# A change to a kernel

A Trainium2 kernel in Tile. Each change is traced through the code before it is run; then its result is given, and at the end why.

## The inputs

From the reference program:

~~~python
kernel_name = 'mk_conv_attn_hybrid_d2_conv_nchw256_b1f00c'
~~~

The reference program's inputs, by name, type and shape:

~~~text
x: float32 [4, 256, 64, 64]
L0_conv_w_in: float32 [256, 256]
L0_conv_w_out: float32 [256, 256]
L0_conv_w_gate: float32 [256, 256]
L0_conv_b_gate: float32 [256]
L0_conv_ln_g: float32 [256]
L0_conv_ln_b: float32 [256]
L0_conv_m_in_w: float32 [1024, 256]
L0_conv_m_conv_w: float32 [512, 4]
L0_conv_m_conv_b: float32 [512]
L0_conv_m_xproj_w: float32 [48, 512]
L0_conv_m_dt_w: float32 [512, 16]
L0_conv_m_dt_b: float32 [512]
L0_conv_m_Alog: float32 [512, 16]
L0_conv_m_D: float32 [512]
L0_conv_m_out_w: float32 [256, 512]
L1_attn_W_in: float32 [1160, 256]
L1_attn_conv_w: float32 [640, 4]
L1_attn_conv_b: float32 [640]
L1_attn_dt_bias: float32 [8]
L1_attn_A_log: float32 [8]
L1_attn_Dp: float32 [8]
L1_attn_gnorm_w: float32 [512]
L1_attn_norm_w: float32 [256]
L1_attn_W_out: float32 [256, 512]
L1_ffn_gate_w: float32 [256, 8]
L1_ffn_gate_b: float32 [8]
L1_ffn_w1: float32 [8, 256, 1024]
L1_ffn_b1: float32 [8, 1024]
L1_ffn_w2: float32 [8, 1024, 256]
L1_ffn_b2: float32 [8, 256]
~~~

## The kernel

This version passes the check below. Parts that the changes do not touch are left out, as marked.

~~~python
from contextlib import ExitStack
import concourse.bass as bass
import concourse.tile as tile
from concourse import mybir
from concourse.masks import make_identity
from concourse._compat import with_exitstack
F32 = mybir.dt.float32
U32 = mybir.dt.uint32
AF = mybir.ActivationFunctionType
ALU = mybir.AluOpType
AX = mybir.AxisListType
PSUM = bass.MemoryType.PSUM
DRAM = bass.MemoryType.DRAM
P = 128
T = 256
Q = 128
NS = T // Q
C = 256
DI = 512
KC = C // P
KD = DI // P
NST = 16
DTR = 16
NH = 8
HD = 64
N2 = 64
TAPS = 4
G = 1
DTK = 32
NE = 8
FF = 1024
KF = FF // P
ROW = C + 1
@with_exitstack
def tile_conv_attn_hybrid(ctx: ExitStack, tc: tile.TileContext, a: dict, out: bass.AP, cap: int, st: int):
    nc = tc.nc
    mm = nc.tensor.matmul
    act = nc.scalar.activation
    tt = nc.vector.tensor_tensor
    ts = nc.vector.tensor_scalar
    x = a["x"]
    NB, _, L = x.shape
    NCH = L // T
    NT = NB * L
    NSLOT = NE * cap
    names = iter(range(10**9))
    def nm(s):
        return f"{s}_{next(names)}"
    const = ctx.enter_context(tc.tile_pool(name="const", bufs=1))
    dram1 = ctx.enter_context(tc.tile_pool(name="dram1", bufs=1, space=DRAM))
    t2_d = dram1.tile([NB, C, L], F32, name="t2_d")
    buf_d = dram1.tile([NSLOT, ROW], F32, name="buf_d")
    ans_d = dram1.tile([NSLOT + 1, C], F32, name="ans_d")
    ident = const.tile([P, P], F32, name="ident")
    make_identity(nc, ident)
    dest_all = const.tile([P, NT // P], U32, name="dest_all")
    def column(value):
        t = const.tile([P, 1], F32, name=nm("col"), tag=nm("col"))
        nc.vector.memset(t, value)
        return t
    one_c = column(1.0)
    eps5_c = column(1e-5)
    EPS = 1.1920928955078125e-07
    epsb_c = column(EPS * 1e-5)
    def mixers(es):
        wp = es.enter_context(tc.tile_pool(name="weights", bufs=1))
        dram2 = es.enter_context(tc.tile_pool(name="dram2", bufs=3, space=DRAM))
        wk = es.enter_context(tc.tile_pool(name="work", bufs=1))
        pw = es.enter_context(tc.tile_pool(name="pw", bufs=6, space=PSUM))
        py_p = es.enter_context(tc.tile_pool(name="py", bufs=1, space=PSUM))
        def load(name, eng=nc.sync):
            src = a[name]
            t = wp.tile(list(src.shape), F32, name=f"w_{name}", tag=f"w_{name}")
            eng.dma_start(t, src)
            return t
        def work(shape, tag, bufs=1):
            return wk.tile(shape, F32, name=nm(tag), tag=tag, bufs=bufs)
        def bank():
            return pw.tile([P, 512], F32, name=nm("bank"), tag="w")
        def two(t):
            return t.rearrange("p (m l) -> p m l", m=2)
        def load_x(b, c):
            xin = work([P, KC, T], "xin", 3)
            nc.sync.dma_start(xin, x[b].rearrange("(k p) l -> p k l", p=P)[:, :, c * T : (c + 1) * T])
            return xin
        first_x = load_x(0, 0)
# ... lines 87 to 96 left out
        dt_one = load("dt_one")
        neg_a0 = load("m_Alog")
        m_d = load("m_D")
        m_out = load("m_out_w")
# ... lines 101 to 103 left out
        s_in = load("W_in", nc.scalar)
        s_cw = load("conv_w", nc.scalar)
        s_cb = load("conv_b", nc.scalar)
        s_cwbc = load("conv_w_bc", nc.scalar)
        s_cbbc = load("conv_b_bc", nc.scalar)
# ... lines 109 to 118 left out
        for k in range(KC):
            ts(s_in[:, k], s_in[:, k], s_nw[:, k : k + 1], None, ALU.mult)
        for k in range(KD):
            ts(s_out[:, k], s_out[:, k], s_gn[:, k : k + 1], None, ALU.mult)
        def filled(value, shape, name):
            t = wp.tile(shape, F32, name=name, tag=name)
            nc.gpsimd.memset(t, value)
            return t
        mean_c = filled(1.0 / C, [P, P], "mean_c")
        mean_d = filled(1.0 / DI, [P, P], "mean_d")
        ones = filled(1.0, [P, P], "ones")
        def mask(name, base, cm, step):
            t = wp.tile([P, P], F32, name=name, tag=name)
            nc.gpsimd.affine_select(
                out=t, in_=ones, pattern=[[step, P]], compare_op=ALU.is_ge, fill=0.0, base=base, channel_multiplier=cm
            )
            return t
        upto = mask("upto", 0, -1, 1)
        before = mask("before", -1, -1, 1)
        after = mask("after", -1, 1, -1)
        def diagonal(scales, name):
            rows, n = scales.shape
            t = wp.tile([rows, n, rows], F32, name=name, tag=name)
            for i in range(n):
                nc.gpsimd.tensor_scalar(t[:, i], ident[:rows, :rows], scales[:, i : i + 1], None, ALU.mult)
            return t
        diag_d0 = diagonal(m_d, "diag_d0")
        diag_m = diagonal(m_cw.rearrange("p j k -> p (j k)"), "diag_m")
        diag_d1 = diagonal(s_d, "diag_d1")
        diag_x = diagonal(s_cw.rearrange("p j k -> p (j k)"), "diag_x")
        diag_bc = diagonal(s_cwbc.rearrange("p j k -> p (j k)"), "diag_bc")
        pt_s = pw.tile([P, 512], F32, name="setup_t", tag="w")
        w_nat = wk.tile([P, KC, C], F32, name="w_nat", tag="sq", bufs=1)
        for m in range(KC):
            for k in range(KC):
                nc.tensor.transpose(
                    pt_s[:, (m * KC + k) * P : (m * KC + k + 1) * P], w_in[:, k, m * P : (m + 1) * P], ident
                )
        nc.scalar.copy(w_nat, pt_s.rearrange("p (m l) -> p m l", m=KC))
        pt_s = pw.tile([P, 512], F32, name="setup_g", tag="w")
        for k in range(KC):
            for m in range(KC):
# ... lines 161 to 166 left out
                )
        nc.scalar.copy(w_gate, pt_s.rearrange("p (k g) -> p k g", k=KC))
        w_cen = wp.tile([P, KC, C], F32, name="w_cen", tag="w_cen")
        w_mean = wp.tile([P, KC], F32, name="w_mean", tag="w_mean")
        for k in range(KC):
            nc.vector.tensor_reduce(w_mean[:, k : k + 1], w_in[:, k], AX.X, ALU.add)
        ts(w_mean, w_mean, -1.0 / C, None, ALU.mult)
        for k in range(KC):
            ts(w_cen[:, k], w_in[:, k], w_mean[:, k : k + 1], None, ALU.add)
        w_res = w_in
        for k in range(KC):
            blk = w_res[:, k, k * P : (k + 1) * P]
            tt(blk, blk, ident, ALU.add)
        m_inb = wp.tile([P, 2 * KD], F32, name="m_inb", tag="m_inb")
        pt_s = pw.tile([P, 512], F32, name="setup_b", tag="w")
# ... lines 182 to 187 left out
        rank = wp.tile([P, NE], F32, name="rank", tag="rank")
        nc.gpsimd.iota(rank, pattern=[[-1, NE]], base=NE, channel_multiplier=0, allow_small_or_imprecise_dtypes=True)
        base_slot = wp.tile([P, NE], F32, name="base_slot", tag="base_slot")
# ... lines 191 to 193 left out
        seen = wp.tile([P, NE], F32, name="seen", tag="seen")
        nc.gpsimd.memset(seen, 0.0)
        zrow = 1
        zeros = wp.tile([P, zrow * ROW], F32, name="zeros", tag="zeros")
        nc.gpsimd.memset(zeros, 0.0)
        def clear_rows():
            for r in range(0, NSLOT, P * zrow):
                k = min(zrow, (NSLOT - r) // P)
                nc.scalar.dma_start(
                    buf_d[r : r + P * k, :].rearrange("(p k) w -> p (k w)", p=P), zeros[:, : k * ROW]
                )
            nc.scalar.dma_start(ans_d[NSLOT : NSLOT + 1, :], zeros[0:1, :C])
        SETS = "natural_log_exp_and_others"
        nc.scalar.preload_act_table_set(SETS)
        def silus(*tiles):
            for t in tiles:
                tc.keep_in_program_order(act(t, t, AF.Silu))
            return tc.keep_in_program_order(nc.scalar.preload_act_table_set(SETS))
        def inv_sqrt(dst, src, eps, scale=1.0):
            act(dst, src, AF.Ln, bias=eps, scale=scale)
            act(dst, dst, AF.Exp, scale=-0.5)
        def mean_square(src, mean, nk):
            sq = work([P, nk, T], "sq") if nk == KC else big()
            act(sq, src, AF.Square)
            pv = bank()
            for k in range(nk):
                mm(pv[:, :T], mean, sq[:, k], start=k == 0, stop=k == nk - 1)
            return pv[:, :T]
        def centred(src):
            pm = bank()
            for k in range(KC):
                mm(pm[:, :T], mean_c, src[:, k], start=k == 0, stop=k == KC - 1)
            xc = work([P, KC, T], "xc", 2)
            tt(xc, src, pm[:, None, :T].to_broadcast([P, KC, T]), ALU.subtract)
            return xc, mean_square(xc, mean_c, KC)
        def over_channels(t):
            return t[:, None, :].to_broadcast([P, KC, T])
        def halo(raw, tag, first):
            if first:
                nc.gpsimd.memset(raw[:, :, : TAPS - 1], 0.0)
            else:
                nc.gpsimd.tensor_copy(raw[:, :, : TAPS - 1], carry[tag])
        def keep(raw, tag):
            tail = work([raw.shape[0], raw.shape[1], TAPS - 1], f"tail_{tag}", 2)
            nc.gpsimd.tensor_copy(tail, raw[:, :, T:])
            carry[tag] = tail
        def big(pattern="p (j l) -> p j l", **dims):
            return work([P, KD * T], "big", 4).rearrange(pattern, **(dims or {"l": T}))
        carry = {}
        da_bufs = []
        for i in range(2):
            t = wp.tile([P, KD, T + 1], F32, name=f"da{i}", tag=f"da{i}")
            nc.gpsimd.memset(t[:, :, 0:1], 0.0)
            da_bufs.append(t)
        da_turn = [0]
        class Chunk:
            pass
        def front0(k_):
            first = k_.c == 0
            xin = k_.xin
            pc = two(bank())
            for m in range(KC):
                for k in range(KC):
                    mm(pc[:, m], w_cen[:, k, m * P : (m + 1) * P], xin[:, k], start=k == 0, stop=k == KC - 1)
            pv = mean_square(pc, mean_c, KC)
            k_.pre0 = pre0 = work([P, KC + 2 * KD, T], "pre0", 2)
            pg = two(bank())
            for m in range(KC):
                for k in range(KC):
                    mm(pg[:, m], w_gate[:, k, m * P : (m + 1) * P], xin[:, k], start=k == 0, stop=k == KC - 1)
            yield
            rstd = work([P, T], "rstd")
            inv_sqrt(rstd, pv, eps5_c)
            t = work([P, KC, T], "t")
            tt(t, pc, over_channels(rstd), ALU.mult)
            for k in range(KC):
                act(pre0[:, k], pg[:, k], AF.Identity, bias=b_gate[:, k : k + 1])
            yield
            raw = work([P, KD, TAPS - 1 + T], "raw0")
            halo(raw, "raw0", first)
            for half in range(2):
                for mp in range(2):
                    pi = two(bank())
# ... lines 277 to 294 left out
        def mid0(k_, loaded):
            xs = k_.pre0[:, KC + KD :]
            z = k_.pre0[:, :KC]
            with tc.issue_after(loaded.ins):
                act(z, z, AF.Exp, scale=-1.0)
            act(z, z, AF.Ln, bias=one_c)
            act(z, z, AF.Exp, scale=-1.0)
            rows = DTK + 2 * NST
            pd = bank()
            for k in range(KD):
                mm(pd[:rows, :T], m_xp[:, k], xs[:, k], start=k == 0, stop=k == KD - 1)
            dbl = work([rows, T], "dbl", 2)
            act(dbl, pd[:rows, :T], AF.Identity, bias=dt_one)
            k_.bc_d = dram2.tile([2, NST, T], F32, name=nm("bc_d"), tag="bc_d")
            nc.sync.dma_start(k_.bc_d.rearrange("s n l -> (s n) l"), dbl[DTK:rows])
            yield
            e = big()
            k_.dt = dt = work([P, KD, T], "dt", 2)
            for mp in range(2):
                pp = two(bank())
                for m in range(2):
                    j = mp * 2 + m
                    mm(pp[:, m], m_dtw[:, j * P : (j + 1) * P], dbl[: DTR + 1], start=True, stop=True)
                act(e[:, mp * 2 : mp * 2 + 2], pp, AF.Abs)
                act(dt[:, mp * 2 : mp * 2 + 2], pp, AF.Relu)
            act(e, e, AF.Exp, scale=-1.0)
            yield
            w = big()
            act(w, e, AF.Identity, bias=one_c)
            nc.vector.scalar_tensor_tensor(e, w, -1.0, e, ALU.add, ALU.subtract)
            act(w, w, AF.Ln)
            tt(w, w, e, ALU.subtract)
            tt(dt, dt, w, ALU.add)
            yield
        def scan0(k_):
            first = k_.c == 0
            dt = k_.dt
            xs = k_.pre0[:, KC + KD :]
            u = work([P, KD, T], "u")
            tt(u, dt, xs, ALU.mult)
            py = py_p.tile([P, KD, T], F32, name=nm("py"), tag="py")
            hlast = work([P, NST, KD], "hlast", 2)
            bc = None
            def decays(n):
                da = da_bufs[da_turn[0] % len(da_bufs)]
                da_turn[0] += 1
                for j in range(KD):
                    act(da[:, j, 1:], dt[:, j], AF.Exp, scale=neg_a0[:, j, n : n + 1])
                return da
            after_this = decays(0)
            for n in range(NST):
                if n % G == 0:
                    bc = work([P, 2, G, T], "bc", 3)
                    for s in range(2):
                        nc.sync.dma_start(bc[:, s], k_.bc_d[s, n : n + G, :].partition_broadcast(P))
                da = after_this
                if n + 1 < NST:
                    after_this = decays(n + 1)
                h = work([P, KD, T + 1], "h", 2)
                if first:
                    nc.gpsimd.memset(h[:, :, 0:1], 0.0)
                else:
                    nc.gpsimd.tensor_copy(h[:, :, 0], carry["h"][:, n])
                tt(h[:, :, 1:], u, bc[:, 0, n % G, None, :].to_broadcast([P, KD, T]), ALU.mult)
                flat = h.rearrange("p j l -> p (j l)")
                nc.vector.tensor_tensor_scan(flat, da.rearrange("p j l -> p (j l)"), flat, 0.0, ALU.mult, ALU.add)
                nc.gpsimd.tensor_copy(hlast[:, n], h[:, :, T])
                p = work([P, KD, T], "p", 2)
                tt(p, h[:, :, 1:], bc[:, 1, n % G, None, :].to_broadcast([P, KD, T]), ALU.mult)
                for mp in range(2):
                    mm(py[:, mp * 2 : mp * 2 + 2], ident, p[:, mp * 2 : mp * 2 + 2], start=n == 0, stop=False)
                yield
            carry["h"] = hlast
            for j in range(KD):
                mm(py[:, j], diag_d0[:, j], xs[:, j], start=False, stop=j % 2 == 1)
            k_.g = g = big()
            for mp in range(2):
                sl = slice(mp * 2, mp * 2 + 2)
                tt(g[:, sl], k_.pre0[:, KC + mp * 2 : KC + mp * 2 + 2], py[:, sl], ALU.mult)
        def tail0(k_):
            g, z, xin = k_.g, k_.pre0[:, :KC], k_.xin
            po = two(bank())
            for m in range(KC):
                for k in range(KD):
                    mm(po[:, m], m_out[:, k, m * P : (m + 1) * P], g[:, k], start=k == 0, stop=k == KD - 1)
            tt(z, z, po, ALU.mult)
            yield
            po = two(bank())
            for m in range(KC):
                for k in range(KC):
                    mm(po[:, m], w_res[:, k, m * P : (m + 1) * P], xin[:, k], start=k == 0, stop=False)
                for k in range(KC):
                    mm(po[:, m], w_out[:, k, m * P : (m + 1) * P], z[:, k], start=False, stop=k == KC - 1)
            k_.x1 = x1 = work([P, KC, T], "x1")
            nc.scalar.copy(x1, po)
            yield
        def front1(k_):
            first = k_.c == 0
            x1 = k_.x1
            xc, pv = centred(x1)
            rstd = work([P, T], "rstd")
            inv_sqrt(rstd, pv, eps5_c)
            rboth = work([P, T], "rboth")
            inv_sqrt(rboth, pv, epsb_c, scale=1.0 + EPS)
            xn = work([P, KC, T], "xn")
            tt(xn, xc, over_channels(rboth), ALU.mult)
            k_.res = res = work([P, KC, T], "res1", 2)
            tt(res, xc, over_channels(rstd), ALU.mult)
            tt(res, res, x1, ALU.add)
            yield
            raw = work([P, KD, TAPS - 1 + T], "raw1")
            rbc = work([N2, 2, TAPS - 1 + T], "rbc")
            halo(raw, "raw1", first)
            halo(rbc, "rbc", first)
            k_.pre1 = pre1 = work([P, 2 * KD, T], "pre1")
            for mp in range(2):
                pi = two(bank())
                for m in range(2):
                    o = DI + (mp * 2 + m) * P
                    for k in range(KC):
                        mm(pi[:, m], s_in[:, k, o : o + P], xn[:, k], start=k == 0, stop=k == KC - 1)
                nc.scalar.copy(raw[:, mp * 2 : mp * 2 + 2, TAPS - 1 :], pi)
            pi = two(bank())
            for m in range(2):
                o = 2 * DI + m * N2
                for k in range(KC):
                    mm(pi[:N2, m], s_in[:, k, o : o + N2], xn[:, k], start=k == 0, stop=k == KC - 1)
            nc.scalar.copy(rbc[:, :, TAPS - 1 :], pi[:N2])
            keep(raw, "raw1")
            keep(rbc, "rbc")
            yield
            o = 2 * DI + 2 * N2
            pd = bank()
            for s in range(NS):
                for k in range(KC):
                    mm(
                        pd[:, s * NH : (s + 1) * NH],
                        xn[:, k, s * Q : (s + 1) * Q],
                        s_in[:, k, o : o + NH],
                        start=k == 0,
                        stop=k == KC - 1,
                    )
            v = work([P, NS, NH], "dv", 2)
            tt(v, pd[:, : NS * NH].rearrange("p (s h) -> p s h", s=NS), s_dtb[:, None].to_broadcast([P, NS, NH]), ALU.add)
            k_.dt1 = dt = work([P, NS, NH], "dt1", 2)
            e = work([P, NS, NH], "de", 2)
            w = work([P, NS, NH], "dw", 2)
            act(e, v, AF.Abs)
            act(e, e, AF.Exp, scale=-1.0)
            act(w, e, AF.Identity, bias=one_c)
            nc.vector.scalar_tensor_tensor(e, w, -1.0, e, ALU.add, ALU.subtract)
            act(w, w, AF.Ln)
            tt(w, w, e, ALU.subtract)
            nc.vector.scalar_tensor_tensor(dt, v, 0.0, w, ALU.max, ALU.add)
            k_.da1 = da = work([P, NS, NH], "da1", 2)
            tt(da, dt, neg_a1[:, None].to_broadcast([P, NS, NH]), ALU.mult)
            for mp in range(2):
                pi = two(bank())
                for m in range(2):
                    o = (mp * 2 + m) * P
                    for k in range(KC):
                        mm(pi[:, m], s_in[:, k, o : o + P], xn[:, k], start=k == 0, stop=k == KC - 1)
                nc.scalar.copy(pre1[:, mp * 2 : mp * 2 + 2], pi)
            yield
            k_.bcs = bcs = work([N2, 2, T], "bcs")
            pi = two(bank())
            for m in range(2):
                for k in range(TAPS):
                    mm(pi[:N2, m], diag_bc[:, m * TAPS + k], rbc[:, m, k : k + T], start=k == 0, stop=k == TAPS - 1)
                act(bcs[:, m], pi[:N2, m], AF.Identity, bias=s_cbbc[:, m : m + 1])
            for mp in range(2):
                pi = two(bank())
                for m in range(2):
                    j = mp * 2 + m
                    for k in range(TAPS):
                        mm(pi[:, m], diag_x[:, j * TAPS + k], raw[:, j, k : k + T], start=k == 0, stop=k == TAPS - 1)
                    act(pre1[:, KD + j], pi[:, m], AF.Identity, bias=s_cb[:, j : j + 1])
                yield
        def ssd(k_):
            sz = k_.pre1[:, :KD]
            xs = k_.pre1[:, KD:]
            bcs, dt, da = k_.bcs, k_.dt1, k_.da1
            if k_.c == 0:
                state = work([N2, NH * HD], "state", 2)
                nc.gpsimd.memset(state, 0.0)
                carry["state"] = state
            for s in range(NS):
                sl = slice(s * Q, (s + 1) * Q)
                state = carry["state"]
                cum = big("p (h l) -> p h l", l=Q)
                tt(
                    cum,
                    upto[:, None].to_broadcast([P, NH, Q]),
                    da[:, s, :, None].to_broadcast([P, NH, Q]),
                    ALU.mult,
                )
                decay = big("p (h l) -> p h l", l=Q)
                cdec = work([N2, NH, Q], "cdec")
                hh = NH // 2
                for i in range(2):
                    seg = bank()
                    mm(seg, after, cum[:, i * hh : (i + 1) * hh], start=True, stop=True)
                    act(decay[:, i * hh : (i + 1) * hh], seg.rearrange("p (h l) -> p h l", h=hh), AF.Exp)
                for i in range(2):
                    seg = bank()
                    mm(seg[:N2], ones[:, :N2], cum[:, i * hh : (i + 1) * hh], start=True, stop=True)
                    act(cdec[:, i * hh : (i + 1) * hh], seg[:N2].rearrange("p (h l) -> p h l", h=hh), AF.Exp)
                tt(cdec, cdec, bcs[:, 1, None, sl].to_broadcast([N2, NH, Q]), ALU.mult)
                yield
                pe = bank()
                mm(pe[:, :NH], after, da[:, s], start=True, stop=True)
                mm(pe[:N2, NH : 2 * NH], ones[:, :N2], da[:, s], start=True, stop=True)
                dend = work([P, 2, NH], "dend", 2)
                act(dend[:, 0], pe[:, :NH], AF.Exp)
                act(dend[:N2, 1], pe[:N2, NH : 2 * NH], AF.Exp)
                pg = bank()
                mm(pg[:, :Q], bcs[:, 0, sl], bcs[:, 1, sl], start=True, stop=True)
                gm = work([P, Q], "gm", 2)
                tt(gm, pg[:, :Q], upto, ALU.mult)
                tt(decay, decay, gm[:, None].to_broadcast([P, NH, Q]), ALU.mult)
                px = bank()
                for j in range(KD):
                    nc.tensor.transpose(px[:, j * P : (j + 1) * P], xs[:, j, sl], ident)
                pb = bank()
                nc.tensor.transpose(pb[:, :N2], bcs[:, 0, sl], ident[:N2, :N2])
                bt = work([P, N2], "bt", 2)
                nc.scalar.copy(bt, pb[:, :N2])
                xdt = work([P, NH, HD], "xdt")
                tt(
                    xdt,
                    px.rearrange("p (h d) -> p h d", h=NH),
                    dt[:, s, :, None].to_broadcast([P, NH, HD]),
                    ALU.mult,
                )
                yield
                po = bank().rearrange("p (j l) -> p j l", j=KD)
                def half(h):
                    return po[h % 2 * HD : (h % 2 + 1) * HD, h // 2]
                for j in range(KD):
                    mm(po[:, j], diag_d1[:, j], xs[:, j, sl], start=j == 0, stop=False, skip_group_check=True)
                for h in range(NH):
                    mm(half(h), xdt[:, h], decay[:, h], start=False, stop=False, skip_group_check=True)
                for h in range(NH):
                    mm(
                        half(h),
                        state[:, h * HD : (h + 1) * HD],
                        cdec[:, h],
                        start=False,
                        stop=h == NH - 1,
                        skip_group_check=True,
                    )
                tt(sz[:, :, sl], sz[:, :, sl], po, ALU.mult)
                tt(xdt, xdt, dend[:, 0, :, None].to_broadcast([P, NH, HD]), ALU.mult)
                ph = bank()
                mm(ph[:N2], bt, xdt, start=True, stop=True)
                new = work([N2, NH * HD], "state", 2)
                tt(
                    new.rearrange("p (h d) -> p h d", h=NH),
                    state.rearrange("p (h d) -> p h d", h=NH),
                    dend[:N2, 1, :, None].to_broadcast([N2, NH, HD]),
                    ALU.mult,
                )
                tt(new, new, ph[:N2], ALU.add)
                carry["state"] = new
                yield
        def back1(k_):
            b, c = k_.b, k_.c
            sz = k_.pre1[:, :KD]
            pm = mean_square(sz, mean_d, KD)
            rr = work([P, T], "rr")
            inv_sqrt(rr, pm, eps5_c)
            po = two(bank())
            for m in range(KC):
                for k in range(KD):
                    mm(po[:, m], s_out[:, k, m * P : (m + 1) * P], sz[:, k], start=k == 0, stop=k == KD - 1)
            t2 = work([P, KC, T], "t2")
            tt(t2, po, over_channels(rr), ALU.mult)
            tt(t2, t2, k_.res, ALU.add)
            nc.sync.dma_start(t2_d[b].rearrange("(k p) l -> p k l", p=P)[:, :, c * T : (c + 1) * T], t2)
            yield
            xc, pv = centred(t2)
            rstd = work([P, T], "rstd")
            inv_sqrt(rstd, pv, eps5_c)
            tt(xc, xc, over_channels(rstd), ALU.mult)
            pl = bank()
            for s in range(NS):
                for k in range(KC):
                    mm(
                        pl[:, s * NE : (s + 1) * NE],
                        xc[:, k, s * Q : (s + 1) * Q],
                        g_w[:, k],
                        start=k == 0,
# ... lines 587 to 595 left out
            def small(tag):
                return work([P, NS, NE], tag, 2)
            def per(t):
                return t[:, :, None].to_broadcast([P, NS, NE])
            def along(t):
                return t[:, None].to_broadcast([P, NS, NE])
# ... lines 602 to 648 left out
        def then(*gens):
            for g in gens:
                yield from g
# ... lines 652 to 659 left out
        SILU = 7
        def at(i):
            return chunks[i] if 0 <= i < n_chunks else None
        def run(gen):
            for _ in gen:
                pass
# ... lines 666 to 696 left out
    def experts(es):
        wp = es.enter_context(tc.tile_pool(name="expert_w", bufs=2))
        wk = es.enter_context(tc.tile_pool(name="expert_work", bufs=2))
        pt_p = es.enter_context(tc.tile_pool(name="pt", bufs=2, space=PSUM))
        ph_p = es.enter_context(tc.tile_pool(name="ph", bufs=4, space=PSUM))
        po_p = es.enter_context(tc.tile_pool(name="po", bufs=2, space=PSUM))
        cp = es.enter_context(tc.tile_pool(name="expert_const", bufs=1))
        one_row = cp.tile([1, P], F32, name="one_row")
        nc.vector.memset(one_row, 1.0)
        zero = cp.tile([P, C], F32, name="zero")
        nc.vector.memset(zero, 0.0)
        nj = st // P
        for e in range(NE):
            w1 = wp.tile([P, KC, FF], F32, name=nm("w1"), tag="w1")
            nc.sync.dma_start(w1, a["w1"][e].rearrange("(k p) f -> p k f", p=P))
            w2 = wp.tile([P, KF, C], F32, name=nm("w2"), tag="w2")
            nc.sync.dma_start(w2, a["w2"][e].rearrange("(k p) d -> p k d", p=P))
            b1 = wp.tile([P, KF], F32, name=nm("b1"), tag="b1")
            nc.sync.dma_start(b1, a["b1"][e])
            b2 = wp.tile([1, C], F32, name=nm("b2"), tag="b2")
            nc.sync.dma_start(b2, a["b2"][e : e + 1])
            for r in range(e * cap, (e + 1) * cap, st):
                rows = wk.tile([P, nj, ROW], F32, name=nm("rows"), tag="rows", bufs=3)
                nc.sync.dma_start(rows, buf_d[r : r + st].rearrange("(j p) w -> p j w", p=P))
                xt = wk.tile([P, KC, st], F32, name=nm("xt"), tag="xt")
                for k in range(KC):
                    pt = pt_p.tile([P, st], F32, name=nm("pt"), tag="pt")
# ... lines 724 to 726 left out
                hid = wk.tile([P, KF, st], F32, name=nm("hid"), tag="hid")
                for f in range(KF):
                    ph = ph_p.tile([P, st], F32, name=nm("ph"), tag="ph")
# ... lines 730 to 735 left out
                y = wk.tile([P, nj, C], F32, name=nm("y"), tag="y")
                fixed = wk.tile([P, nj, C], F32, name=nm("fixed"), tag="fixed")
                ok = wk.tile([P, nj, C], U32, name=nm("ok"), tag="ok", bufs=1)
                for j in range(nj):
                    po = po_p.tile([P, C], F32, name=nm("po"), tag="po")
# ... lines 741 to 750 left out
    def combine(es):
        wk = es.enter_context(tc.tile_pool(name="out_work", bufs=3))
        pt_p = es.enter_context(tc.tile_pool(name="out_ps", bufs=6, space=PSUM))
        W = 512
        nj = W // P
        for b in range(NB):
            for c in range(L // W):
                sl = slice(c * W, (c + 1) * W)
                t2 = wk.tile([P, KC, W], F32, name=nm("t2o"), tag="t2o")
                nc.sync.dma_start(t2, t2_d[b].rearrange("(k p) l -> p k l", p=P)[:, :, sl])
                rows = wk.tile([P, nj, C], F32, name=nm("ansrows"), tag="ansrows")
# ... lines 762 to 769 left out
                for k in range(KC):
                    pt = pt_p.tile([P, W], F32, name=nm("pto"), tag="pto")
# ... lines 772 to 778 left out
def layouts(i):
    import numpy as np
    def blocks(w):
        w = np.asarray(w)
        return w.reshape(-1, P, w.shape[1]).transpose(1, 0, 2)
    def cols(v):
        return np.asarray(v).reshape(-1, P).T
    def wide(w):
        pad = np.zeros((w.shape[0], DTK - DTR), w.dtype)
        return np.concatenate([w[:, :DTR], pad, w[:, DTR:]], axis=1)
    def spread(v):
        return np.broadcast_to(np.asarray(v), (P, len(v)))
    l0 = {k[8:]: np.asarray(v) for k, v in i.items() if k.startswith("L0_conv_")}
    at = {k[8:]: np.asarray(v) for k, v in i.items() if k.startswith("L1_attn_")}
    ff = {k[7:]: np.asarray(v) for k, v in i.items() if k.startswith("L1_ffn_")}
    x = np.asarray(i["x"])
    arrays = {
        "x": x.reshape(x.shape[0], x.shape[1], -1),
        "w_in": blocks(l0["w_in"].T),
        "w_gate": blocks(l0["w_gate"].T),
# ... lines 799 to 805 left out
        "m_dt_w": np.concatenate([l0["m_dt_w"].T, l0["m_dt_b"][None]]),
        "dt_one": np.eye(DTK + 2 * NST, dtype=np.float32)[:, DTR : DTR + 1],
        "m_Alog": blocks(l0["m_Alog"]),
        "m_D": cols(l0["m_D"]),
        "m_out_w": blocks(l0["m_out_w"].T),
        "w_out": blocks(l0["w_out"].T),
        "W_in": blocks(at["W_in"].T),
        "conv_w": blocks(at["conv_w"][:DI]),
        "conv_b": cols(at["conv_b"][:DI]),
        "conv_w_bc": at["conv_w"][DI:].reshape(2, N2, TAPS).transpose(1, 0, 2),
        "conv_b_bc": at["conv_b"][DI:].reshape(2, N2).T,
        "dt_bias": spread(at["dt_bias"]),
        "A_log": spread(at["A_log"]),
        "Dp": cols(np.repeat(at["Dp"], HD)),
        "gnorm_w": cols(at["gnorm_w"]),
        "norm_w": cols(at["norm_w"]),
        "W_out": blocks(at["W_out"].T),
        "gate_w": blocks(ff["gate_w"]),
        "gate_b": spread(ff["gate_b"]),
        "w1": ff["w1"],
        "b1": ff["b1"].reshape(NE, KF, P).transpose(0, 2, 1),
        "w2": ff["w2"],
        "b2": ff["b2"],
    }
    return {k: np.ascontiguousarray(v) for k, v in arrays.items()}
def kernel(**inputs):
# ... lines 832 to 834 left out
    given = layouts(inputs)
    nb, _, hh, ww = inputs["x"].shape
    cap = max(1, math.ceil(1.25 * nb * hh * ww / NE))
    nc = bacc.Bacc("TRN2", target_bir_lowering=False, num_devices=1)
    arrays, args = {}, {}
    for name, v in given.items():
        arrays[f"in_{name}_dram"] = v
        args[name] = nc.dram_tensor(
            f"in_{name}_dram", v.shape, mybir.dt.from_np(v.dtype), kind="ExternalInput"
        ).ap()
    out = nc.dram_tensor("out_dram", (nb, C, hh * ww), F32, kind="ExternalOutput").ap()
# ... lines 846 to 850 left out
~~~

## The check

Each version is built for the chip and then run in the instruction-level simulator with its race detector on. The run must end, and the outputs must be finite and agree with the reference within bounds. A version can fail by a data race, a semaphore race, a deadlock, NaN or inf, wrong values, a read of memory that it has not written, or a refusal by the build. The simulator fills memory that was never written with NaN and refuses most reads of bytes that still belong to an earlier tile. Tile gives a tile its slot at its first write; tiles of one tag take their slots in the order in which the code first writes them, while other ready work may be reordered; a deadlock over slots is found when the kernel is built. The race detector takes semaphore waits and drains, with what follows from them, as order. Queue order serves between TensorE's matmuls and transposes, except in the row-tile case below; on another engine it does not order a compute instruction's write after an earlier compute instruction's read, whatever the distance. It also counts as data races, when nothing orders them, two engines on one PSUM bank and 32-partition quadrant, reads included; two matmuls from different row tiles of one tiling mode into one bank and quadrant; and two Pool instructions in which different Q7 cores both read or both write the same 16 partitions, the cores being counted from each operand's start partition. A wait on an engine's compute instruction covers its earlier compute instructions. Most reads of SBUF or PSUM bytes last written under another tensor's name are refused, padding included.

## Change 1, to the kernel above

~~~diff
--- before.py
+++ after.py
@@ -25,7 +25,6 @@
 HD = 64
 N2 = 64
 TAPS = 4
-G = 1
 DTK = 32
 NE = 8
 FF = 1024
@@ -66,7 +65,8 @@
         wp = es.enter_context(tc.tile_pool(name="weights", bufs=1))
         dram2 = es.enter_context(tc.tile_pool(name="dram2", bufs=3, space=DRAM))
         wk = es.enter_context(tc.tile_pool(name="work", bufs=1))
-        pw = es.enter_context(tc.tile_pool(name="pw", bufs=6, space=PSUM))
+        pw = es.enter_context(tc.tile_pool(name="pw", bufs=4, space=PSUM))
+        pu = es.enter_context(tc.tile_pool(name="pu", bufs=1, space=PSUM))
         py_p = es.enter_context(tc.tile_pool(name="py", bufs=1, space=PSUM))
         def load(name, eng=nc.sync):
             src = a[name]
@@ -146,7 +146,7 @@
         diag_m = diagonal(m_cw.rearrange("p j k -> p (j k)"), "diag_m")
         diag_d1 = diagonal(s_d, "diag_d1")
         diag_x = diagonal(s_cw.rearrange("p j k -> p (j k)"), "diag_x")
-        diag_bc = diagonal(s_cwbc.rearrange("p j k -> p (j k)"), "diag_bc")
+        diag_bc = diagonal(s_cwbc, "diag_bc")
         pt_s = pw.tile([P, 512], F32, name="setup_t", tag="w")
         w_nat = wk.tile([P, KC, C], F32, name="w_nat", tag="sq", bufs=1)
         for m in range(KC):
@@ -223,7 +223,7 @@
             pm = bank()
             for k in range(KC):
                 mm(pm[:, :T], mean_c, src[:, k], start=k == 0, stop=k == KC - 1)
-            xc = work([P, KC, T], "xc", 2)
+            xc = work([P, KC, T], "xc")
             tt(xc, src, pm[:, None, :T].to_broadcast([P, KC, T]), ALU.subtract)
             return xc, mean_square(xc, mean_c, KC)
         def over_channels(t):
@@ -242,7 +242,7 @@
         carry = {}
         da_bufs = []
         for i in range(2):
-            t = wp.tile([P, KD, T + 1], F32, name=f"da{i}", tag=f"da{i}")
+            t = wp.tile([P, KD, T], F32, name=f"da{i}", tag=f"da{i}")
             nc.gpsimd.memset(t[:, :, 0:1], 0.0)
             da_bufs.append(t)
         da_turn = [0]
@@ -323,8 +323,13 @@
             act(w, e, AF.Identity, bias=one_c)
             nc.vector.scalar_tensor_tensor(e, w, -1.0, e, ALU.add, ALU.subtract)
             act(w, w, AF.Ln)
-            tt(w, w, e, ALU.subtract)
+            nc.gpsimd.tensor_tensor(dt, dt, e, ALU.subtract)
             tt(dt, dt, w, ALU.add)
+            yield
+            if k_.c:
+                k_.e0 = e0 = work([P, KD, NST], "e0")
+                tt(e0, neg_a0, dt[:, :, 0:1].to_broadcast([P, KD, NST]), ALU.mult)
+                act(e0, e0, AF.Exp)
             yield
         def scan0(k_):
             first = k_.c == 0
@@ -333,37 +338,66 @@
             u = work([P, KD, T], "u")
             tt(u, dt, xs, ALU.mult)
             py = py_p.tile([P, KD, T], F32, name=nm("py"), tag="py")
-            hlast = work([P, NST, KD], "hlast", 2)
-            bc = None
+            hlast = work([P, KD, NST], "hlast", 2)
+            acc = work([P, KD, T], "acc")
+            before_it = carry.get("h")
+            if not first:
+                e0 = k_.e0
             def decays(n):
                 da = da_bufs[da_turn[0] % len(da_bufs)]
                 da_turn[0] += 1
                 for j in range(KD):
-                    act(da[:, j, 1:], dt[:, j], AF.Exp, scale=neg_a0[:, j, n : n + 1])
+                    act(da[:, j, 1:], dt[:, j, 1:], AF.Exp, scale=neg_a0[:, j, n : n + 1])
                 return da
+            def joined(n0, n1):
+                nc.gpsimd.tensor_tensor(e0[:, :, n0:n1], e0[:, :, n0:n1], before_it[:, :, n0:n1], ALU.mult)
+            def add_up(src, start):
+                for mp in range(2):
+                    sl = slice(mp * 2, mp * 2 + 2)
+                    mm(py[:, sl], ident, src[:, sl], start=start, stop=False)
+            if not first:
+                joined(0, NST // 2)
             after_this = decays(0)
             for n in range(NST):
-                if n % G == 0:
-                    bc = work([P, 2, G, T], "bc", 3)
-                    for s in range(2):
-                        nc.sync.dma_start(bc[:, s], k_.bc_d[s, n : n + G, :].partition_broadcast(P))
                 da = after_this
                 if n + 1 < NST:
                     after_this = decays(n + 1)
-                h = work([P, KD, T + 1], "h", 2)
-                if first:
-                    nc.gpsimd.memset(h[:, :, 0:1], 0.0)
+                bc = work([P, 2, T], "bc", 3)
+                for s in range(2):
+                    nc.sync.dma_start(bc[:, s], k_.bc_d[s, n, :].partition_broadcast(P))
+                ub = pu.tile([P, KD, T], F32, name=nm("ub"), tag="ub")
+                tt(ub, u, bc[:, 0, None, :].to_broadcast([P, KD, T]), ALU.mult)
+                if not first:
+                    tt(ub[:, :, 0], ub[:, :, 0], e0[:, :, n], ALU.add)
+                h = work([P, KD, T], "h", 3)
+                nc.vector.tensor_tensor_scan(
+                    h.rearrange("p j l -> p (j l)"),
+                    da.rearrange("p j l -> p (j l)"),
+                    ub.rearrange("p j l -> p (j l)"),
+                    0.0,
+                    ALU.mult,
+                    ALU.add,
+                )
+                nc.scalar.copy(hlast[:, :, n], h[:, :, T - 1])
+                c_n = bc[:, 1, None, :]
+                if n % 3 == 0:
+                    p = work([P, KD, T], "p", 2)
+                    for mp in range(2):
+                        sl = slice(mp * 2, mp * 2 + 2)
+                        nc.gpsimd.tensor_tensor(p[:, sl], h[:, sl], c_n.to_broadcast([P, 2, T]), ALU.mult)
+                    add_up(p, n == 0)
+                elif n == 1:
+                    tt(acc, h, c_n.to_broadcast([P, KD, T]), ALU.mult)
                 else:
-                    nc.gpsimd.tensor_copy(h[:, :, 0], carry["h"][:, n])
-                tt(h[:, :, 1:], u, bc[:, 0, n % G, None, :].to_broadcast([P, KD, T]), ALU.mult)
-                flat = h.rearrange("p j l -> p (j l)")
-                nc.vector.tensor_tensor_scan(flat, da.rearrange("p j l -> p (j l)"), flat, 0.0, ALU.mult, ALU.add)
-                nc.gpsimd.tensor_copy(hlast[:, n], h[:, :, T])
-                p = work([P, KD, T], "p", 2)
-                tt(p, h[:, :, 1:], bc[:, 1, n % G, None, :].to_broadcast([P, KD, T]), ALU.mult)
-                for mp in range(2):
-                    mm(py[:, mp * 2 : mp * 2 + 2], ident, p[:, mp * 2 : mp * 2 + 2], start=n == 0, stop=False)
+                    p = work([P, KD, T], "p", 2)
+                    tt(p, h, c_n.to_broadcast([P, KD, T]), ALU.mult)
+                    for mp in range(2):
+                        sl = slice(mp * 2, mp * 2 + 2)
+                        nc.gpsimd.tensor_tensor(acc[:, sl], acc[:, sl], p[:, sl], ALU.add)
+                if n == 1 and not first:
+                    joined(NST // 2, NST)
                 yield
+            add_up(acc, False)
             carry["h"] = hlast
             for j in range(KD):
                 mm(py[:, j], diag_d0[:, j], xs[:, j], start=False, stop=j % 2 == 1)
@@ -403,7 +437,7 @@
             tt(res, res, x1, ALU.add)
             yield
             raw = work([P, KD, TAPS - 1 + T], "raw1")
-            rbc = work([N2, 2, TAPS - 1 + T], "rbc")
+            rbc = work([P, 1, TAPS - 1 + T], "rbc")
             halo(raw, "raw1", first)
             halo(rbc, "rbc", first)
             k_.pre1 = pre1 = work([P, 2 * KD, T], "pre1")
@@ -414,12 +448,11 @@
                     for k in range(KC):
                         mm(pi[:, m], s_in[:, k, o : o + P], xn[:, k], start=k == 0, stop=k == KC - 1)
                 nc.scalar.copy(raw[:, mp * 2 : mp * 2 + 2, TAPS - 1 :], pi)
-            pi = two(bank())
-            for m in range(2):
-                o = 2 * DI + m * N2
-                for k in range(KC):
-                    mm(pi[:N2, m], s_in[:, k, o : o + N2], xn[:, k], start=k == 0, stop=k == KC - 1)
-            nc.scalar.copy(rbc[:, :, TAPS - 1 :], pi[:N2])
+            pi = bank()[:, :T]
+            o = 2 * DI
+            for k in range(KC):
+                mm(pi, s_in[:, k, o : o + P], xn[:, k], start=k == 0, stop=k == KC - 1)
+            nc.scalar.copy(rbc[:, 0, TAPS - 1 :], pi)
             keep(raw, "raw1")
             keep(rbc, "rbc")
             yield
@@ -456,12 +489,11 @@
                         mm(pi[:, m], s_in[:, k, o : o + P], xn[:, k], start=k == 0, stop=k == KC - 1)
                 nc.scalar.copy(pre1[:, mp * 2 : mp * 2 + 2], pi)
             yield
-            k_.bcs = bcs = work([N2, 2, T], "bcs")
-            pi = two(bank())
-            for m in range(2):
-                for k in range(TAPS):
-                    mm(pi[:N2, m], diag_bc[:, m * TAPS + k], rbc[:, m, k : k + T], start=k == 0, stop=k == TAPS - 1)
-                act(bcs[:, m], pi[:N2, m], AF.Identity, bias=s_cbbc[:, m : m + 1])
+            k_.bcs = bcs = work([P, T], "bcs")
+            pi = bank()[:, :T]
+            for k in range(TAPS):
+                mm(pi, diag_bc[:, k], rbc[:, 0, k : k + T], start=k == 0, stop=k == TAPS - 1)
+            act(bcs, pi, AF.Identity, bias=s_cbbc)
             for mp in range(2):
                 pi = two(bank())
                 for m in range(2):
@@ -474,8 +506,13 @@
             sz = k_.pre1[:, :KD]
             xs = k_.pre1[:, KD:]
             bcs, dt, da = k_.bcs, k_.dt1, k_.da1
+            hh = NH // 2
+            cc = work([P, T], "cc")
+            for g in range(2):
+                nc.sync.dma_start(cc[g * N2 : (g + 1) * N2], bcs[N2:])
+            halves = [slice(g * N2, (g + 1) * N2) for g in range(2)]
             if k_.c == 0:
-                state = work([N2, NH * HD], "state", 2)
+                state = work([P, hh, HD], "state", 2)
                 nc.gpsimd.memset(state, 0.0)
                 carry["state"] = state
             for s in range(NS):
@@ -489,34 +526,33 @@
                     ALU.mult,
                 )
                 decay = big("p (h l) -> p h l", l=Q)
-                cdec = work([N2, NH, Q], "cdec")
-                hh = NH // 2
                 for i in range(2):
                     seg = bank()
                     mm(seg, after, cum[:, i * hh : (i + 1) * hh], start=True, stop=True)
                     act(decay[:, i * hh : (i + 1) * hh], seg.rearrange("p (h l) -> p h l", h=hh), AF.Exp)
-                for i in range(2):
-                    seg = bank()
-                    mm(seg[:N2], ones[:, :N2], cum[:, i * hh : (i + 1) * hh], start=True, stop=True)
-                    act(cdec[:, i * hh : (i + 1) * hh], seg[:N2].rearrange("p (h l) -> p h l", h=hh), AF.Exp)
-                tt(cdec, cdec, bcs[:, 1, None, sl].to_broadcast([N2, NH, Q]), ALU.mult)
+                seg = bank()
+                for g, hs in enumerate(halves):
+                    mm(seg[hs], ones[:, :N2], cum[:, g::2], start=True, stop=True)
+                cdec = work([P, hh, Q], "cdec")
+                act(cdec, seg.rearrange("p (h l) -> p h l", h=hh), AF.Exp)
+                tt(cdec, cdec, cc[:, None, sl].to_broadcast([P, hh, Q]), ALU.mult)
                 yield
                 pe = bank()
                 mm(pe[:, :NH], after, da[:, s], start=True, stop=True)
-                mm(pe[:N2, NH : 2 * NH], ones[:, :N2], da[:, s], start=True, stop=True)
-                dend = work([P, 2, NH], "dend", 2)
-                act(dend[:, 0], pe[:, :NH], AF.Exp)
-                act(dend[:N2, 1], pe[:N2, NH : 2 * NH], AF.Exp)
+                for g, hs in enumerate(halves):
+                    mm(pe[hs, NH : NH + hh], ones[:, :N2], da[:, s, g::2], start=True, stop=True)
+                dend = work([P, NH + hh], "dend", 2)
+                act(dend, pe[:, : NH + hh], AF.Exp)
                 pg = bank()
-                mm(pg[:, :Q], bcs[:, 0, sl], bcs[:, 1, sl], start=True, stop=True)
-                gm = work([P, Q], "gm", 2)
+                mm(pg[:, :Q], bcs[:N2, sl], cc[:N2, sl], start=True, stop=True)
+                gm = work([P, Q], "gm")
                 tt(gm, pg[:, :Q], upto, ALU.mult)
                 tt(decay, decay, gm[:, None].to_broadcast([P, NH, Q]), ALU.mult)
                 px = bank()
                 for j in range(KD):
                     nc.tensor.transpose(px[:, j * P : (j + 1) * P], xs[:, j, sl], ident)
                 pb = bank()
-                nc.tensor.transpose(pb[:, :N2], bcs[:, 0, sl], ident[:N2, :N2])
+                nc.tensor.transpose(pb[:, :N2], bcs[:N2, sl], ident[:N2, :N2])
                 bt = work([P, N2], "bt", 2)
                 nc.scalar.copy(bt, pb[:, :N2])
                 xdt = work([P, NH, HD], "xdt")
@@ -535,26 +571,16 @@
                 for h in range(NH):
                     mm(half(h), xdt[:, h], decay[:, h], start=False, stop=False, skip_group_check=True)
                 for h in range(NH):
-                    mm(
-                        half(h),
-                        state[:, h * HD : (h + 1) * HD],
-                        cdec[:, h],
-                        start=False,
-                        stop=h == NH - 1,
-                        skip_group_check=True,
-                    )
+                    hs, q = halves[h % 2], h // 2
+                    mm(half(h), state[hs, q], cdec[hs, q], start=False, stop=h == NH - 1, skip_group_check=True)
                 tt(sz[:, :, sl], sz[:, :, sl], po, ALU.mult)
-                tt(xdt, xdt, dend[:, 0, :, None].to_broadcast([P, NH, HD]), ALU.mult)
-                ph = bank()
-                mm(ph[:N2], bt, xdt, start=True, stop=True)
-                new = work([N2, NH * HD], "state", 2)
-                tt(
-                    new.rearrange("p (h d) -> p h d", h=NH),
-                    state.rearrange("p (h d) -> p h d", h=NH),
-                    dend[:N2, 1, :, None].to_broadcast([N2, NH, HD]),
-                    ALU.mult,
-                )
-                tt(new, new, ph[:N2], ALU.add)
+                tt(xdt, xdt, dend[:, :NH, None].to_broadcast([P, NH, HD]), ALU.mult)
+                ph = bank()[:, : hh * HD].rearrange("p (h d) -> p h d", h=hh)
+                for g, hs in enumerate(halves):
+                    mm(ph[hs], bt, xdt[:, g::2], start=True, stop=True)
+                new = work([P, hh, HD], "state", 2)
+                tt(new, state, dend[:, NH:, None].to_broadcast([P, hh, HD]), ALU.mult)
+                tt(new, new, ph, ALU.add)
                 carry["state"] = new
                 yield
         def back1(k_):
@@ -812,8 +838,8 @@
         "W_in": blocks(at["W_in"].T),
         "conv_w": blocks(at["conv_w"][:DI]),
         "conv_b": cols(at["conv_b"][:DI]),
-        "conv_w_bc": at["conv_w"][DI:].reshape(2, N2, TAPS).transpose(1, 0, 2),
-        "conv_b_bc": at["conv_b"][DI:].reshape(2, N2).T,
+        "conv_w_bc": at["conv_w"][DI:],
+        "conv_b_bc": at["conv_b"][DI:][:, None],
         "dt_bias": spread(at["dt_bias"]),
         "A_log": spread(at["A_log"]),
         "Dp": cols(np.repeat(at["Dp"], HD)),
~~~

### Trace

1. The diff, in order.
- `G` is removed.
- `pw` goes from 6 to 4 banks; `pu` is new with one buffer.
- `diag_bc` is built from a 2-D `s_cwbc`.
- `xc` has one buffer; `da` tiles are T wide.
- mid0: a GpSimd subtract on `dt`, one more yield, new tag `e0`.
- scan0: `hlast` is [P,KD,NST], `acc` is new, `ub` is in PSUM, `h` has 3 buffers, and products are split between VectorE, GpSimd and PSUM.
- front1: `rbc` and `bcs` use 128 partitions.
- ssd: `cc`, `cdec`, `dend`, `state`, `ph` are stacked in two 64-partition halves.
- layouts: `conv_w_bc`, `conv_b_bc`.

2. PSUM space. `ub` is 4*256*4 = 4096 bytes, 2 banks. `py` is 2 banks. 4 + 2 + 2 = 8 banks, exactly full.

3. Do 4 `w` banks lock up? front0's first segment holds `pc`, `pv`, `pg` over a yield. The fourth bank must serve everyone else. If front1 follows, `pm` is released by the `xc` subtract, then `pv` takes that bank and is released by the two `Ln` reads. In back1, `pm` is released by `Ln` before `po` is needed. In ssd, `pe`, `pg`, `px`, `pb` are each released by one reader whose inputs are earlier, and `po` needs only earlier tiles. No printed segment needs two late banks at once. The driver lines are left out.

4. One buffer of `xc`. front1 frees it at `tt(res, xc, ...)` in the same segment. back1 keeps it into left-out lines. A cycle would need front1 of one chunk emitted inside back1 of another. `x1`, `xn`, `pre1` and `bcs` have single buffers, and `then` chains generators, which suggests sequence but does not prove it. Left open as a small risk.

5. SBUF growth. Added: `h` 3*4096 - 2*4112 = 4064, `acc` 4096, `e0` 256, `cc` 1024, together 9440. Removed: `xc` 2048, `cdec` 2048, `state` 2*1024, `rbc` 1036, `bcs` 1024, `gm` 512, plus the `da` columns (32) and small tails. The net is about 0.7 KB. `diag_bc` stays at 2048 bytes (8*64*4 against 4*128*4). The total cannot be formed.

6. Softplus. Before: dt + (w - e). Now (dt - e) + w, the same apart from rounding. Operands are in SBUF, legal for GpSimd.

7. `e0`. `neg_a0` is [P,4,16], and dt[:, :, 0:1] broadcasts to it. The `Exp` gives the decay of column 0. It is written when `k_.c` is nonzero and read when `first` is false, the same condition. Would the single buffer block? The next chunk's write waits for the read at n=15 of the current scan; that read depends on this chunk's `ub` and `e0` only, so it can be issued ahead. The extra yield matters only if the left-out driver counts calls without draining; no printed line shows that.

8. Is column 0 right? `memset(t[:, :, 0:1], 0.0)` zeroes it for each j, and `act(da[:, j, 1:], dt[:, j, 1:], ...)` writes 255 columns, never column 0. The flat scan over 1024 elements therefore restarts at each j with state = ub[j,0]. For a later chunk `ub[:, :, 0]` gains e0*hprev, which is exp(A*dt0)*h. The recurrence holds.

9. `joined(0, 8)` runs before n=0, and `joined(8, 16)` after n=1. The reads of n=0..7 find the first half, n=8..15 the second. `before_it` is the previous `hlast`, in the same [P,KD,NST] order, all 16 columns written by `nc.scalar.copy(hlast[:, :, n], ...)`. It is taken before `carry["h"] = hlast`. Each half is multiplied once.

10. Operands of the scan. `tt(ub, u, bc)` has two SBUF inputs and a 4-byte PSUM output. The column update has one PSUM input, and so does the scan (`da` is in SBUF). The Trainium skill allows a VectorE instruction one PSUM tensor input, and reports that trn2 can read several banks in one instruction; that covers the two-bank `ub`. Only VectorE touches those banks, so no second engine collides. GpSimd never receives `ub` or `py`.

11. Sum into `py`. n=0 goes direct with start on both banks; 3,6,9,12,15 go direct; n=1 writes `acc`; 2,4,5,7,8,10,11,13,14 add to it through `p`. 6+1+9 = 16 terms. `add_up(acc, False)` comes before the D term, whose j=1 and j=3 close the banks. `acc` is fully written at n=1 before any read. GpSimd operands start at partition 0, so each core keeps its own 16 partitions.

12. `bc`: `k_.bc_d[s, n, :]` gives [T], broadcast to [P,T], matching `bc[:, s]`. `c_n` is [P,1,T] and broadcasts to 2 or 4 rows.

13. B/C convolution. Columns 1024..1151 of `s_in` are the old 1024..1087 and 1088..1151. `conv_w[DI:]` is [128,4], so `diagonal` unpacks 128 and 4. The bias is [128,1]. `bcs[:64]` is B and `bcs[64:]` is C, each channel with its own taps. The halo and tail have shape [128,1,3].

14. `cc` receives C on both halves by two DMAs, so all 128 partitions are written before `cdec` and `pg` read it. `pg` pairs partitions 0-63 of both operands. The Silu calls are left out; the old first segment of ssd read `bcs` too, so the required order is unchanged.

15. Head indexing. `cum[:, g::2]` places head 2q+g at half g, slot q. `state[hs, q]` and `cdec[hs, q]` use g = h%2, q = h//2. `half(h)` has the same partitions and column. `da[:, s, g::2]` and `xdt[:, g::2]` agree, so `dend[:, NH:]` and `ph` line up with `new`. `dend` reads 12 columns of `pe`: 8 on all partitions, 4 from each half, all written.

16. Row tiles. State matmuls of even h use rows 0-63 and write quadrants 0-1 of `po`; odd h use rows 64-127 and write quadrants 2-3. Do two row tiles meet in one bank and quadrant? The bank is shared, the quadrants are not, so the conflict rule is not met. Earlier K=128 matmuls into those quadrants are another tiling mode. The Trainium skill states that start partitions of operands and output choose the tile, and 0 and 64 are legal.

17. Start flags. `seg`, `pe` and `ph` use start=True for each half; this clears bits only in the written quadrants, and only bits. `pe[:, :NH]` is complete beforehand, so its data stays. In `po` only j=0 starts, over all quadrants; later first writes find clear bits and overwrite, and the rest add.

18. Weighing. No certain fault follows from the printed lines. The riskiest new access is the odd-head state matmul into the bank shared with even heads, closed by `return po[h % 2 * HD : (h % 2 + 1) * HD, h // 2]`, which keeps the quadrants apart. What remains is slot deadlock from 4 banks and one `xc`, or SBUF space, both resting on left-out lines. The forecast is a pass.

Verdict before the run: it passes the check (chance of passing: 80 in 100).

### Result

The version passed the check.

## Why change 1 passed

A near version failed with a data race:

~~~text
PsumBankConflict: PSUM bank conflict (core 0): PE WRITE(bank_240_1412) and the earlier PE WRITE(bank_240_1412) both use PSUM bank 0, partitions 64-95, and nothing orders them: the earlier instruction is PE instruction #291 and engine PE is only synchronized with PE instructions through #273. PSUM collision: two Tensor Engine matmuls from different row tiles (stationary operands at SBUF partitions 64 and 0, tiling mode 64x64) write the same PSUM bank quadrant (partitions 64-127 and 64-127) without ordering. The PE array runs different row tiles of one tiling mode concurrently; on trn2 this is NRT error 1004 (PSUM_COLLISION) at 4 or more fp32 columns per matmul and silently wrong sums at 1-2 c [cut]
~~~

From that version to this one:

~~~diff
--- before.py
+++ after.py
@@ -533,5 +533,5 @@
                 seg = bank()
                 for g, hs in enumerate(halves):
-                    mm(seg[hs], ones[:, :N2], cum[:, g * hh : (g + 1) * hh], start=True, stop=True)
+                    mm(seg[hs], ones[:, :N2], cum[:, g::2], start=True, stop=True)
                 cdec = work([P, hh, Q], "cdec")
                 act(cdec, seg.rearrange("p (h l) -> p h l", h=hh), AF.Exp)
@@ -541,5 +541,5 @@
                 mm(pe[:, :NH], after, da[:, s], start=True, stop=True)
                 for g, hs in enumerate(halves):
-                    mm(pe[hs, NH : NH + hh], ones[:, :N2], da[:, s, g * hh : (g + 1) * hh], start=True, stop=True)
+                    mm(pe[hs, NH : NH + hh], ones[:, :N2], da[:, s, g::2], start=True, stop=True)
                 dend = work([P, NH + hh], "dend", 2)
                 act(dend, pe[:, : NH + hh], AF.Exp)
@@ -571,13 +571,12 @@
                 for h in range(NH):
                     mm(half(h), xdt[:, h], decay[:, h], start=False, stop=False, skip_group_check=True)
-                order = (0, 5, 1, 4, 2, 7, 3, 6)
-                for h in order:
-                    hs, q = halves[h // hh], h % hh
-                    mm(half(h), state[hs, q], cdec[hs, q], start=False, stop=h == order[-1], skip_group_check=True)
+                for h in range(NH):
+                    hs, q = halves[h % 2], h // 2
+                    mm(half(h), state[hs, q], cdec[hs, q], start=False, stop=h == NH - 1, skip_group_check=True)
                 tt(sz[:, :, sl], sz[:, :, sl], po, ALU.mult)
                 tt(xdt, xdt, dend[:, :NH, None].to_broadcast([P, NH, HD]), ALU.mult)
                 ph = bank()[:, : hh * HD].rearrange("p (h d) -> p h d", h=hh)
                 for g, hs in enumerate(halves):
-                    mm(ph[hs], bt, xdt[:, g * hh : (g + 1) * hh], start=True, stop=True)
+                    mm(ph[hs], bt, xdt[:, g::2], start=True, stop=True)
                 new = work([P, hh, HD], "state", 2)
                 tt(new, state, dend[:, NH:, None].to_broadcast([P, hh, HD]), ALU.mult)
~~~

The riskiest place is the group of state matmuls in ssd. They contract over 64 partitions and all write one bank, `po`. In this version `hs, q = halves[h % 2], h // 2` picks the row tile from head parity, and `half(h)` picks the output partitions from the same parity. Even heads use rows 0-63 and write partitions 0-63; odd heads use rows 64-127 and write 64-127. No quadrant receives two row tiles.

The near version used `halves[h // hh]` with `order = (0, 5, 1, 4, 2, 7, 3, 6)`. Head 5 sits in rows 64-127 and head 1 in rows 0-63, yet both are odd and write partitions 64-127. The message names stationary operands at partitions 64 and 0, mode 64x64, both writing 64-127. The pair is likely heads 5 and 1, since the message prints no head. The `g::2` slices of `cum`, `da` and `xdt` carry the parity layout through `cdec`, `dend` and `ph`, so values still match their heads.

The deciding rule is in the message and on the Trainium skill's PSUM page: different row tiles of one tiling mode may not write one bank and quadrant unordered. The skill gives error 1004 or silently wrong sums on trn2. The chip was not run.

The trace in hindsight. The forecast was right. Step 16 decided it, and step 15 confirmed that the heads stay matched. Step 10 overreaches: it says the multi-bank read statement "covers the two-bank `ub`", but `tt(ub, u, ...)` also writes 4096 bytes over two banks, and the page line speaks only of reads; the simulator accepts the write, the chip is not run. The recounts in step 5 (9440 bytes added, about 0.7 KB net) and step 11 (6 + 1 + 9 = 16) hold. Steps 3, 4, 5, 7 and 14 leaned in part on left-out lines or an unformed total. The result settles, for this build and simulation, that four `w` banks and one `xc` give no deadlock, that SBUF fits, and that the extra yield and the Silu order do no harm.

To carry over. When a change packs 64-row matmuls into halves of the PE array, list for each matmul its stationary start partition and its output quadrants, and check that no bank and quadrant gets unordered writes from two row tiles of one tiling mode.
